# A change to a kernel

A Trainium2 kernel in raw Bass. Each change is traced through the code before it is run; then its result is given, and at the end why.

## The inputs

From the reference program:

~~~python
kernel_name = 'mk_xattn_ffn_d4_seqx_r4_a17d77'
~~~

The reference program's inputs, by name, type and shape:

~~~text
x: float32 [8, 256, 256]
ctx_1024: float32 [8, 77, 256]
fside_SxS2_0: float32 [256, 77]
L0_xattn_Wq: float32 [16, 256, 16]
L0_xattn_bq: float32 [16, 16]
L0_xattn_Wk: float32 [16, 256, 16]
L0_xattn_bk: float32 [16, 16]
L0_xattn_Wv: float32 [16, 256, 16]
L0_xattn_bv: float32 [16, 16]
L0_xattn_Wo: float32 [256, 256]
L0_xattn_bo: float32 [256]
L0_ffn_w1: float32 [1024, 256]
L0_ffn_conv_w: float32 [1024, 1, 3]
L0_ffn_conv_b: float32 [1024]
L0_ffn_w2: float32 [256, 1024]
L1_xattn_Wq: float32 [256, 256]
L1_xattn_Wk: float32 [256, 256]
L1_xattn_Wv: float32 [256, 256]
L1_xattn_Wp: float32 [256, 256]
L1_xattn_bp: float32 [256]
L1_xattn_ln_g: float32 [16]
L1_xattn_ln_b: float32 [16]
L1_ffn_in_proj_w: float32 [768, 256]
L1_ffn_in_proj_b: float32 [768]
L1_ffn_out_w: float32 [256, 256]
L1_ffn_out_b: float32 [256]
L1_ffn_gate_w: float32 [8, 256]
L1_ffn_gate_b: float32 [8]
L1_ffn_w1: float32 [8, 1024, 256]
L1_ffn_b1: float32 [8, 1024]
L1_ffn_w2: float32 [8, 256, 1024]
L1_ffn_b2: float32 [8, 256]
L1_ffn_ln1_g: float32 [256]
L1_ffn_ln1_b: float32 [256]
L1_ffn_ln2_g: float32 [256]
L1_ffn_ln2_b: float32 [256]
L2_xattn_Wq: float32 [256, 256]
L2_xattn_Wkv: float32 [256, 512]
L2_xattn_Wo: float32 [256, 256]
L2_xattn_rel_bias: float32 [32, 16]
L2_ffn_signatures_raw: float32 [64, 256]
L2_ffn_knot_values: float32 [8]
L2_ffn_temperature: float32 [1]
L2_ffn_compress_w1: float32 [256, 64]
L2_ffn_compress_b1: float32 [64]
L2_ffn_compress_w2: float32 [64, 2]
L2_ffn_compress_b2: float32 [2]
L2_ffn_spline_w1: float32 [64, 2, 16]
L2_ffn_spline_b1: float32 [64, 16]
L2_ffn_spline_w2: float32 [64, 16, 1]
L2_ffn_spline_b2: float32 [64, 1]
L2_ffn_directions: float32 [64, 256]
L2_ffn_norm_gamma: float32 [256]
L2_ffn_norm_beta: float32 [256]
L2_ffn_output_scale: float32 [1]
L3_ffn_weight: float32 [256, 256]
~~~

## The kernel

This version passes the check below. Parts that the changes do not touch are left out, as marked.

~~~python
from contextlib import ExitStack
import numpy as np
import concourse.bass as bass
from concourse import mybir
F32 = mybir.dt.float32
BF16 = mybir.dt.bfloat16
U32 = mybir.dt.uint32
ALU = mybir.AluOpType
ACT = mybir.ActivationFunctionType
AX = mybir.AxisListType
P = 128
B = 8
S = 256
T = S // P
NT = B * T
D = 256
C = D // P
S2 = 77
H = 16
# ... lines 20 to 22 left out
FF = 1024
FC = FF // P
E = 8
G = 128
NTILES = 64
NCL = 8
TPC = NTILES // NCL
GRID = 16
COMP = 64
KNOTS = 8
BUCKETS = 32
NREL = S + S2 - 1
TABLE = 3 * GRID + GRID + 1 + D
# ... lines 36 to 42 stand in the diff
    out = (rel > 0).astype(np.int32) * half
    rel = np.abs(rel)
    far = np.log(np.maximum(rel, 1).astype(np.float32) / np.float32(exact)) / np.float32(np.log(128 / exact))
    far = exact + (far * np.float32(half - exact)).astype(np.int32)
    return out + np.where(rel < exact, rel, np.minimum(far, half - 1))
PACK0 = dict(ident=P, ones=P, blk=HC, iota=NTILES,
# ... lines 49 to 51 left out
PACK1 = dict(before=P, in_w=C * 3 * D, in_b=3 * D, out_w=C * D, out_b=D, gate_w=C * E, gate_b=E, eb1=E * FC, eb2=D,
# ... lines 53 to 69 left out
    def inc(self, ins):
        ins.then_inc(self.sem, 1)
        self.n += 1
        if self.reg is None:
            self.base += 1
            self.n = 0
    def sync(self):
        value = self.base + self.n
        if self.reg is not None:
            value = self.reg * self.per + value
        self.eng.wait_ge(self.sem, value)
    def link(self, ins):
        self.inc(ins)
        self.sync()
def program(nc, pack0, pack1, pack2, x_in, ctx_in, ctxT_in, w1T_in, w2T_in, ew1_in, ew2_in, out):
    with ExitStack() as ctx:
        def sb(name, shape, dt=F32):
            return ctx.enter_context(nc.sbuf_tensor(name, shape, dt))
        def sem(name):
            return ctx.enter_context(nc.semaphore(name))
        def sems(stage, *names):
            return {"stage": stage, **{n: sem(f"{stage}_{n}") for n in names}}
        X = sb("X", [P, NT, D])
# ... lines 93 to 95 left out
        W1 = sb("W1", [P, N1])
        BIAS2 = sb("BIAS2", [P, T, H, S2])
        big = sb("big", [P, 4 * NT * D])
        scr = sb("scr", [P, 12288])
        identb = sb("identb", [P, P], BF16)
        neghalf = sb("neghalf", [P, NT * H])
        PS = ctx.enter_context(nc.psum_tensor("PS", [P, 8, 512], F32))
        assert N2 + KEEP0 <= N0, (N2 + KEEP0, N0)
        w = {}
        for tensor, pack, at in ((W0, PACK0, 0), (W1, PACK1, 0), (W0, PACK2, KEEP0)):
# ... lines 106 to 108 left out
        ident, ones, blk, iota = w["ident"], w["ones"], w["blk"], w["iota"]
        def kc(name, n):
            return w[name].rearrange("p (c n) -> p c n", c=C)
        def bank(b, n=512, at=0, parts=P):
            return PS[0:parts, b, at:at + n]
        class Cut:
            def __init__(self, tensor, at=0, end=None):
                self.t, self.at, self.end = tensor, at, end
            def __call__(self, n, parts=P, dt=F32):
                words = n if dt != BF16 else n // 2
                v = self.t[0:parts, self.at:self.at + words]
                self.at += words
                assert self.end is None or self.at <= self.end, (self.at, self.end)
                assert self.at <= self.t.shape[1], self.at
                return v.bitcast(BF16) if dt == BF16 else v
# ... lines 124 to 133 left out
        dve_chain = sem("dve_chain")
        consts_ready = sem("consts_ready")
        out_stored = sem("out_stored")
        def stage_end(eng, name):
            eng.drain().then_inc(stage_done, 1)
            eng.wait_ge(stage_done, 4 * stage_number[name])
        var_ready, rstd_ready, z_ready = (sem(n) for n in ("var_ready", "rstd_ready", "z_ready"))
        def nth(s, i):
            return i + B * NORMS.index(s["stage"])
        def ln_dve(ch, v, i, s, z, src=None):
# ... lines 144 to 172 left out
        CHUNKS = [min(P * c, HS - P) for c in range(NCH)]
# ... lines 174 to 177 left out
        for c in range(NCH):
            at, done = CHUNKS[c], (CHUNKS[c - 1] + P if c else 0)
# ... lines 180 to 186 left out
        F_END = 3 * C * FF + FC * (S + 2) + FC * 3 * P
# ... lines 188 to 199 left out
        F_END = C * FF + FC * D + (C * FF + FC * D) // 2 + FC * (S + 2) + FC * 3 * P
# ... lines 201 to 210 left out
        cut = Cut(big, C * FF + FC * D, F_END)
# ... lines 212 to 231 left out
        at_ = sems("att", "w_centered", "k_psum", "v_psum", "v_kept", "vb_zero", "vb_done", "ring_full", "ring_free",
                   "var_ready", "rstd_ready", "z_ready", "s_full", "s_free", "max_ready", "sub_ready", "p_ready",
                   "o_full", "on_ready", "ot_full", "ot_ready", "y_full", "y_done",
                   "ksq_ready", "kvar_ready", "kr_ready", "kn_ready", "kb_ready", "qsq_ready", "qvar_ready", "qr_ready", "qn_ready", "xb_ready", "vb_done_too")
        AHEAD = {0: 2, 1: 3, 2: 2}
        KR_EARLY = 4
        def extras(lay, u):
# ... lines 239 to 245 stand in the diff
            return first + ([("q", j)] if j < B else [])
        def ring_order(lay):
            if lay == 1:
                yield from (("z", 0), ("q", 0), ("z", 1), ("q", 1), ("kt", 0), ("qt", 0), ("z", 2), ("q", 2), ("kt", 1), ("qt", 1))
            else:
                yield from (("z", 0), ("q", 0), ("z", 1), ("q", 1))
            for u in range(NT):
# ... lines 253 to 258 stand in the diff
                ring[(lay_,) + key_] = len(ring)
        def ring_bank(lay, *key):
            return 4 + ring[(lay,) + key] % 2
        def PTILE(lay, u):
            return NT * lay + u
# ... lines 264 to 274 left out
        def att_dve(v, ch, lay):
            s = at_
            def stats_of(j):
                b = j % 2
                if j >= 2:
                    v.wait_ge(s["z_ready"], SAMPLE(lay, j) - 1)
                for t in range(T):
                    ch.inc(v.bn_stats(a_stats[b][:, t, :], X[:, T * j + t, :]))
                ch.sync()
                for t in range(T):
                    ch.inc(v.bn_aggr(a_mv[b][:, t, :], a_stats[b][:, t, :]))
                ch.sync()
                v.tensor_scalar(a_ve[b], a_mv[b][:, :, 1], EPS, None, ALU.add).then_inc(s["var_ready"], 1)
            def z_of(j):
                b = j % 2
                if j >= 2:
                    v.wait_ge(s["ring_full"], ring[(lay, "z", j - 2)] + 1)
                v.wait_ge(s["rstd_ready"], SAMPLE(lay, j) + 1)
# ... lines 293 to 296 left out
            def scores(u):
                t = u % T
                sc, mx = a_sc[lay][u % 3], a_mx[u % 3]
                v.wait_ge(s["s_full"], PTILE(lay, u) + 1)
                if u >= 3:
                    v.wait_ge(s["ring_full"], ring[(lay, "p", u - 3, 2)] + 1)
# ... lines 303 to 319 left out
            def normed(u):
                o3 = bank(6 + u % 2, H * (DH + 1)).rearrange("p (h d) -> p h d", h=H)
                v.wait_ge(s["o_full"], PTILE(lay, u) + 1)
                if u:
                    v.wait_ge(s["on_ready"], PTILE(lay, u))
# ... lines 325 to 327 left out
            def residual(u):
                if lay != 2:
# ... lines 330 to 335 stand in the diff
                    w3 = w[name].rearrange("p (g d) -> p g d", d=DH)
                    ch.link(v.tensor_reduce(wsum, w3, AX.X, ALU.add))
                    ch.link(v.tensor_scalar(wsum, wsum, 1.0 / DH, None, ALU.mult))
                    v.tensor_tensor(w3, w3, wsum.unsqueeze(2).broadcast_to([P, C * H, DH]), ALU.subtract).then_inc(s["w_centered"], 1)
# ... lines 340 to 343 left out
            def query_vars(j):
                v.wait_ge(s["qsq_ready"], j + 1)
                ch.link(v.tensor_reduce(a_qvar[j % 2], a_qsq.rearrange("p (g d) -> p g d", d=DH), AX.X, ALU.add))
                v.tensor_scalar(a_qvar[j % 2], a_qvar[j % 2], 1.0 / DH, EPS, ALU.mult, ALU.add).then_inc(s["qvar_ready"], 1)
# ... lines 348 to 392 left out
            for u in range(NT + 1):
                i, odd = divmod(u, 2)
# ... lines 395 to 407 left out
                if j < B:
                    if odd:
# ... lines 410 to 415 stand in the diff
            ch.link(v.tensor_reduce(a_kvar[:, n * 2 * H:(n + 1) * 2 * H],
                                    a_ksq[:, n * 2 * D:(n + 1) * 2 * D].rearrange("p (g d) -> p g d", d=DH), AX.X, ALU.add))
            v.tensor_scalar(a_kvar[:, n * 2 * H:(n + 1) * 2 * H], a_kvar[:, n * 2 * H:(n + 1) * 2 * H], 1.0 / DH, EPS,
# ... lines 419 to 421 left out
        def vb_zeroed(g, lay):
            g.memset(a_VB[lay].rearrange("p c k b d -> p (c k b d)"), 0.0).then_inc(at_["vb_zero"], 1)
        def v_ones(g, lay):
            g.memset(a_V[lay][:, :, :, DH:DH + 1].rearrange("p h b d -> p (h b) d"), 1.0).then_inc(at_["vb_zero"], 1)
        def key_rstd(g, j):
            g.wait_ge(at_["kvar_ready"], j // 2 + 1)
            g.tensor_tensor(a_kr[:, j * H:(j + 1) * H], a_kvar[:, j * H:(j + 1) * H], neghalf[0:S2, 0:H],
                            ALU.pow).then_inc(at_["kr_ready"], 1)
        def att_pool(g, lay):
# ... lines 431 to 434 left out
            def biased(j):
                bias = w["bo0" if lay == 0 else "bp1"].unsqueeze(1).broadcast_to([P, T, D])
                g.wait_ge(s["z_ready"], SAMPLE(lay, j) + 1)
                xs = X[:, T * j:T * j + T, :]
                g.tensor_tensor(xs, xs, bias, ALU.add).then_inc(s["xb_ready"], 1)
# ... lines 440 to 445 stand in the diff
            def subtracted(u):
                sc3 = a_sc[lay][u % 3].rearrange("p (h s) -> p h s", h=H)
                g.wait_ge(s["max_ready"], S_FREE(lay, u))
                g.tensor_tensor(sc3, sc3, a_mx[u % 3].unsqueeze(2).broadcast_to([P, H, S2]),
                                ALU.subtract).then_inc(s["sub_ready"], 1)
# ... lines 451 to 467 left out
            for u in range(NT):
                i, odd = divmod(u, 2)
                if lay != 1 and u + 2 < NT:
                    subtracted(u + 2)
                if lay == 1 and not odd and i + 2 < B:
                    if i + 2 >= KR_EARLY:
                        key_rstd(g, i + 2)
                    query_rstd(i + 2)
                if lay != 2 and not odd and i + 1 < B:
# ... lines 477 to 482 stand in the diff
            a.activation(a_V[lay][:, :, 2 * n:2 * n + 2, 0:DH].rearrange("p h b d -> p b h d"),
                         bank(b, parts=S2).rearrange("p (b h d) -> p b h d", b=2, h=H),
                         ACT.Copy).then_inc(s["v_kept"], 1)
        def rows_kept(a, n, b):
            s = at_
            a.wait_ge(s["k_psum"], 4 + n + 1)
            a.activation(a_k1[:, n * 2 * D:(n + 1) * 2 * D], bank(b, parts=S2), ACT.Copy)
            a.activation(a_ksq[:, n * 2 * D:(n + 1) * 2 * D], bank(b, parts=S2), ACT.Square).then_inc(s["ksq_ready"], 1)
        def att_act(a, lay):
            s = at_
            scale = {0: DH ** -0.5, 1: 1.0, 2: 1.0}[lay]
            def taken(*key):
                a.wait_ge(s["ring_full"], ring[(lay,) + key] + 1)
            def extra(kind, j):
                taken(kind, j)
# ... lines 498 to 503 stand in the diff
                            ins = a.activation(a_KB[lay][:, m, w2, j, :], bank(b, S2, m * S2), ACT.Identity,
                                               bias=a_bpar[:, w2:w2 + 1], scale=a_gpar[:, w2:w2 + 1])
                    ins.then_inc(s["ring_free"], 1)
                elif kind == "qt":
                    a.activation(a_QT[j % 2], bank(b).rearrange("p (c n) -> p c n", c=C), ACT.Identity,
                                 bias=a_gq[:, 1:2], scale=a_gq[:, 0:1]).then_inc(s["ring_free"], 1)
                elif lay == 1:
                    if j:
                        a.wait_ge(s["qvar_ready"], j)
                    a.activation(a_qsq, bank(b), ACT.Square).then_inc(s["qsq_ready"], 1)
                    a.activation(a_q1[j % 2], bank(b), ACT.Copy).then_inc(s["ring_free"], 1)
                elif lay == 0:
                    for m in range(C):
                        ins = a.activation(a_QT[j % 2][:, m, :], bank(b, S, m * S), ACT.Identity, bias=w["bq0"][:, m:m + 1])
                    ins.then_inc(s["ring_free"], 1)
                else:
                    a.activation(a_QT[j % 2], bank(b).rearrange("p (c n) -> p c n", c=C), ACT.Copy).then_inc(s["ring_free"], 1)
            def exps(u):
                a.wait_ge(s["sub_ready"], PTILE(lay, u) + 1)
                a.activation(a_sc[lay][u % 3], a_sc[lay][u % 3], ACT.Exp, scale=scale).then_inc(s["p_ready"], 1)
            def probs(u, g):
                taken("p", u, g)
                n = 4 if g < 2 else 2
                a.activation(a_PT[u % 2][:, 4 * g:4 * g + n, :], bank(ring_bank(lay, "p", u, g), n * P).rearrange("p (c n) -> p c n", c=n),
                             ACT.Copy).then_inc(s["ring_free"], 1)
            def outs(u):
                a.wait_ge(s["ot_full"], PTILE(lay, u) + 1)
                a.activation(a_OT, bank(6 + u % 2, D).rearrange("p (c n) -> p c n", c=C), ACT.Copy).then_inc(s["ot_ready"], 1)
# ... lines 532 to 538 left out
            if lay == 0:
                a.wait_ge(s["v_psum"], 6)
                a.activation(w["bo0"], bank(7, D), ACT.Copy)
                a.activation(w["bp1"], bank(7, D, D), ACT.Copy).then_inc(s["w_centered"], 1)
# ... lines 543 to 549 left out
            for u in range(NT + 1):
# ... lines 551 to 557 left out
                if u + 1 < NT:
                    exps(u + 1)
# ... lines 560 to 565 stand in the diff
                    ins = pe.matmul(bank(b, D, r * D, S2), CTXT[:, k, 2 * n + r, :], wt[:, k, :], start=(k == 0), stop=(k == C - 1))
            return ins
        def keys_made(pe, lay, n, b):
            wk = kc(f"wk{lay}", D)
# ... lines 570 to 577 left out
            ins.then_inc(at_["k_psum"], 1)
        def values_made(pe, lay, n, b):
            by_position(pe, kc(f"wv{lay}", D), b, n).then_inc(at_["v_psum"], 1)
        def att_pe(pe, lay):
# ... lines 582 to 598 left out
            def take(*key):
                n = ring[(lay,) + key]
                if n >= 2:
                    pe.wait_ge(s["ring_free"], n - 1)
                return 4 + n % 2
            def extra(kind, j):
                b = take(kind, j)
                if kind == "z":
                    pe.wait_ge(s["z_ready"], SAMPLE(lay, j) + 1)
# ... lines 608 to 613 stand in the diff
                        ins = pe.transpose(bank(b, S2, m * S2), a_k1[:, j * D + m * P:j * D + (m + 1) * P], ident[0:S2, 0:S2])
                elif kind == "qt":
                    pe.wait_ge(s["qn_ready"], j + 1)
                    for t in range(T):
                        for m in range(C):
                            at = t * D + m * P
                            ins = pe.transpose(bank(b, P, m * S + t * P), a_q1[j % 2][:, at:at + P], ident)
                else:
                    pe.wait_ge(s["ring_free"], ring[(lay, "z", j)] + 1)
                    for r in range(2):
                        for k in range(C):
                            if lay == 1:
                                ins = pe.matmul(bank(b, D, r * D), a_zT[lay][j % 2][:, k, r * P:(r + 1) * P], wq[:, k, :],
                                                start=(k == 0), stop=(k == C - 1))
                            else:
                                ins = pe.matmul(bank(b, S, r * S), wq[:, k, r * P:(r + 1) * P], a_zT[lay][j % 2][:, k, :],
                                                start=(k == 0), stop=(k == C - 1))
                ins.then_inc(s["ring_full"], 1)
            def scores(u):
                i, t = divmod(u, T)
                if t == 0:
                    pe.wait_ge(s["ring_free"], ring[(lay, "qt" if lay == 1 else "q", i)] + 1)
                if u == 0 and lay != 1:
                    pe.wait_ge(s["kb_ready"], 4 * (lay // 2) + 4)
                if lay == 1:
                    if u:
                        pe.wait_ge(s["sub_ready"], PTILE(lay, u))
# ... lines 641 to 648 left out
            def probs(u, g):
                b = take("p", u, g)
                if g == 0:
                    pe.wait_ge(s["p_ready"], PTILE(lay, u) + 1)
                for k in range(4 if g < 2 else 2):
                    at = CHUNKS[4 * g + k]
# ... lines 655 to 672 left out
            def turned(u):
                pe.wait_ge(s["on_ready"], PTILE(lay, u) + 1)
# ... lines 675 to 677 left out
            def projected(u):
                pe.wait_ge(s["ot_ready"], PTILE(lay, u) + 1)
# ... lines 680 to 706 left out
            for u in range(NT + 1):
# ... lines 708 to 717 left out
                    outputs(u, 1)
                if u >= 1:
# ... lines 720 to 725 stand in the diff
        f_w1 = cut(C * FF)
        f_w2 = cut(FC * D)
# ... lines 728 to 731 left out
        cut = Cut(scr)
# ... lines 733 to 755 left out
        ffn0 = sems("ffn0", "wsum_ready", "wsum_psum", "taps_ready", "w_ready", "wide1_ready", "zT_psum", "zT_ready", "h_psum", "g_ready", "y_psum", "silu_ready", "amax_ready", "amaxT_psum",
# ... lines 757 to 762 left out
        def ffn0_dve(v, ch):
            s = ffn0
            def stats_of(i):
                b = i % 2
                for t in range(T):
                    ch.inc(v.bn_stats(f_stats[b][:, t, :], X[:, T * i + t, :]))
                ch.sync()
                for t in range(T):
                    ch.inc(v.bn_aggr(f_mv[b][:, t, :], f_stats[b][:, t, :]))
                ch.sync()
                v.tensor_scalar(f_ve[b], f_mv[b][:, :, 1], EPS, None, ALU.add).then_inc(var_ready, 1)
# ... lines 774 to 892 left out
        def ffn0_act(a):
# ... lines 894 to 906 left out
            def silus(i, p):
# ... lines 908 to 910 left out
                for f in (2 * p, 2 * p + 1):
                    ins = a.activation(f_y[i % 2][:, f, :], bank(2 + p % 2, S, (f % 2) * S), ACT.Silu,
                                       bias=w["conv_b"][:, f:f + 1])
# ... lines 914 to 1024 left out
        cut = Cut(big)
# ... lines 1026 to 1029 left out
        cut = Cut(scr, FF * C + FC * D)
# ... lines 1031 to 1036 left out
        cut = Cut(scr)
# ... lines 1038 to 1073 left out
        cut = Cut(scr, 8192)
# ... lines 1075 to 1084 left out
        qkv = sems("qkv", "var_ready", "rstd_ready", "z_ready", "zT_psum", "zT_ready", "qkv_psum", "q_evac", "v_evac", "z_kept", "bias_psum", "bias_ready")
        samp = sems("samp", "row8_ready", "eb2_psum", "eb2_kept", "v_loaded", "prod_ready", "b_dve", "b_pe", "sub_ready", "exp_ready",
                    "vprod_ready", "d_psum", "cT_ready", "y_full", "y_taken", "var_ready", "rstd_ready", "x1_ready", "xT_psum", "xT_ready",
                    "top_ready", "texp_ready", "sel_ready", "slot_ready")
        rows_zeroed, rows_scattered = sem("rows_zeroed"), sem("rows_scattered")
        moe = sems("moe", "xT_psum", "xT_ready", "h_psum", "h_act", "h_dve", "y_psum", "y_dve", "y_sent")
# ... lines 1091 to 1093 left out
        norm2 = sems("norm2")
# ... lines 1095 to 1114 left out
            v.tensor_scalar(q_rstd, q_mv[:, :, 1], EPS, None, ALU.add).then_inc(s["var_ready"], 1)
# ... lines 1116 to 1136 left out
            g.sem_inc(s["z_kept"], 2)
            g.wait_ge(s["var_ready"], 1)
            g.tensor_tensor(q_rstd, q_rstd, neghalf[:, 0:NT], ALU.pow).then_inc(s["rstd_ready"], 1)
# ... lines 1140 to 1147 left out
            a.sem_inc(s["zT_ready"], 2)
# ... lines 1149 to 1161 left out
        def qkv_pe(pe):
            s = qkv
            in_w = kc("in_w", 3 * D)
# ... lines 1165 to 1169 left out
            pe.sem_inc(s["zT_psum"], 2)
# ... lines 1171 to 1225 left out
        def bias_products(pe, n, b):
            t, k0, kn = BIAS_PARTS[n]
            for k in range(k0, k0 + kn, 4):
                at = t * P + (S2 - 1) - k
# ... lines 1230 to 1272 left out
                v.tensor_scalar(s_ve[u % 2], s_mv[u % 2][:, 1:2], EPS, None, ALU.add).then_inc(s["var_ready"], 1)
# ... lines 1274 to 1404 left out
                g.tensor_tensor(s_rstd[u % 2], s_ve[u % 2], neghalf[:, 0:1], ALU.pow).then_inc(s["rstd_ready"], 1)
# ... lines 1406 to 1461 left out
        def samp_pe(pe):
            s = samp
            out_w, gate_w = kc("out_w", D), kc("gate_w", E)
# ... lines 1465 to 1651 left out
        def norm2_dve(v, ch):
# ... lines 1653 to 1669 left out
            def added(i):
                y = n_y[i % 2]
                v.wait_ge(rstd_ready, nth(s, i) + 1)
# ... lines 1673 to 1687 left out
        def norm2_pool(g):
            s = norm2
            def rstd_of(i):
                g.wait_ge(var_ready, nth(s, i) + 1)
                g.tensor_tensor(n_rstd[i % 2], n_ve[i % 2], neghalf[:, 0:T], ALU.pow).then_inc(rstd_ready, 1)
# ... lines 1693 to 1698 left out
        def norm2_act(a):
            values_kept(a, 2, 0, 6)
            values_kept(a, 2, 1, 7)
            for n in range(4):
                m, half = n // 2, n % 2
                a.wait_ge(at_["k_psum"], 8 + n + 1)
# ... lines 1705 to 1707 left out
                ins.then_inc(at_["kb_ready"], 1)
# ... lines 1709 to 1712 left out
        def norm2_pe(pe):
# ... lines 1714 to 1717 left out
                keys_made(pe, 2, n, n)
            for n in range(2, 4):
# ... lines 1720 to 1732 stand in the diff
        r_pick = cut(NT * NTILES)
        r_comp = cut(NT * 2).rearrange("p (n j) -> p n j", n=NT)
# ... lines 1735 to 1757 stand in the diff
            ch.inc(v.tensor_scalar(r_q, raw, 0.3, None, ALU.is_gt))
# ... lines 1759 to 1839 stand in the diff
            ch.link(v.reciprocal(r_temp, r_temp))
            ch.link(v.tensor_tensor(r_dk[:, 0:KNOTS - 1], w["knots"][:, 1:KNOTS], w["knots"][:, 0:KNOTS - 1], ALU.subtract))
            io = iota[:, 0:NCL].unsqueeze(1).broadcast_to([P, NT, NCL])
# ... lines 1843 to 1849 stand in the diff
                ch.link(v.reciprocal(g_v, g_v))
                ch.link(v.tensor_scalar(g_v, g_v, float(KNOTS - 1), None, ALU.mult))
                ch.link(v.tensor_scalar(g_low, g_v, ROUND, ROUND, ALU.add, ALU.subtract))
                ch.link(v.tensor_tensor(g_val, g_low, g_v, ALU.is_gt))
                ch.link(v.tensor_tensor(g_low, g_low, g_val, ALU.subtract))
                ch.link(v.tensor_scalar(g_low, g_low, float(KNOTS - 2), None, ALU.min))
                ch.link(v.tensor_tensor(g_in, steps, g_low.unsqueeze(2).broadcast_to(segment), ALU.is_equal))
                ch.inc(v.tensor_tensor(g_at, g_in, w["knots"][:, 0:KNOTS - 1].unsqueeze(1).broadcast_to(segment), ALU.mult))
                ch.link(v.tensor_tensor(g_in, g_in, r_dk[:, 0:KNOTS - 1].unsqueeze(1).broadcast_to(segment), ALU.mult))
                ch.inc(v.tensor_reduce(g_val, g_at, AX.X, ALU.add))
                ch.inc(v.tensor_tensor(g_v, g_v, g_low, ALU.subtract))
                ch.link(v.tensor_reduce(g_dif, g_in, AX.X, ALU.add))
                ch.link(v.tensor_tensor(g_v, g_v, g_dif, ALU.mult))
                ch.link(v.tensor_tensor(g_val, g_val, g_v, ALU.add))
                return g_val.rearrange("p (n c) -> p n c", n=NT)
            def first_max(src, onehot):
                ch.link(v.tensor_reduce(r_m, src, AX.X, ALU.max))
                ch.link(v.tensor_tensor(r_eq, src, r_m.unsqueeze(2).broadcast_to([P, NT, NCL]), ALU.is_equal))
                ch.link(v.tensor_scalar(r_eq, r_eq, -float(NCL), float(NCL), ALU.mult, ALU.add))
# ... lines 1869 to 1883 stand in the diff
        def gates_pool(g):
# ... lines 1885 to 1895 stand in the diff
        b_y = cut(T * D).rearrange("p (t d) -> p t d", t=T)
        b_xb = [cut(T * D).rearrange("p (t d) -> p t d", t=T) for _ in range(2)]
        b_ohT = cut(P)
        b_ln = {}
        for kind in "scf":
# ... lines 1901 to 1922 left out
        tail = sems("tail", "var_ready", "rstd_ready", "cz_ready",
# ... lines 1924 to 1945 left out
        def tail_dve(v, ch):
            s = tail
            w3 = kc("w3", D)
            def stats_of(kind, i, src):
                stats, mv_, ve_, rstd_ = b_ln[kind]
                for t in range(T):
                    ch.inc(v.bn_stats(stats[:, t, :], src(t)))
                ch.sync()
                for t in range(T):
                    ch.inc(v.bn_aggr(mv_[:, t, :], stats[:, t, :]))
                ch.sync()
                v.tensor_scalar(ve_, mv_[:, :, 1], EPS, None, ALU.add).then_inc(s["var_ready"], 1)
# ... lines 1958 to 2049 left out
                g.tensor_tensor(rstd_, ve_, neghalf[:, 0:T], ALU.pow).then_inc(s["rstd_ready"], 1)
# ... lines 2051 to 2092 left out
        def tail_pe(pe):
# ... lines 2094 to 2096 left out
            def turn(kind, i):
# ... lines 2098 to 2174 left out
        def out_sp(sp):
            for i in range(B):
                sp.wait_ge(tail["x_ready"], i + 1)
# ... lines 2178 to 2182 left out
        def _(sp):
# ... lines 2184 to 2190 left out
            sp.dma_start(W1[:, :], pack1).then_inc(in_w2, 16)
# ... lines 2192 to 2205 left out
        def _(g):
            g.memset(neghalf[:, :], -0.5).then_inc(consts_ready, 1)
# ... lines 2208 to 2216 left out
            stage_end(g, "qkv")
            samp_pool(g)
            stage_end(g, "samp")
            moe_pool(g)
            stage_end(g, "moe")
            norm2_pool(g)
# ... lines 2223 to 2230 stand in the diff
        @block.scalar
        def _(a):
# ... lines 2233 to 2235 left out
            stage_end(a, "att0")
# ... lines 2237 to 2241 left out
            stage_end(a, "qkv")
            samp_act(a)
            stage_end(a, "samp")
            moe_act(a)
            stage_end(a, "moe")
            norm2_act(a)
# ... lines 2248 to 2255 stand in the diff
        @block.tensor
        def _(pe):
# ... lines 2258 to 2260 left out
            stage_end(pe, "att0")
            ffn0_pe(pe)
            stage_end(pe, "ffn0")
            att_pe(pe, 1)
            stage_end(pe, "att1")
            qkv_pe(pe)
            stage_end(pe, "qkv")
            samp_pe(pe)
# ... lines 2269 to 2280 stand in the diff
        @block.vector
        def _(v):
# ... lines 2283 to 2285 left out
            ch.inc(v.tensor_copy(identb[:, :], ident))
# ... lines 2287 to 2289 left out
            stage_end(v, "ffn0")
            att_dve(v, ch, 1)
            stage_end(v, "att1")
            qkv_dve(v, ch)
            stage_end(v, "qkv")
            samp_dve(v, ch)
# ... lines 2296 to 2307 stand in the diff
def _rows(a):
    return a.reshape(-1, P, a.shape[1]).transpose(1, 0, 2).reshape(P, -1)
# ... lines 2310 to 2328 left out
def kernel(**inputs):
# ... lines 2330 to 2335 left out
    parts0 = dict(
        ident=np.eye(P, dtype=np.float32), ones=np.ones((P, P), np.float32),
# ... lines 2338 to 2347 left out
    parts1 = dict(
        before=np.triu(np.ones((P, P), np.float32), 1),
        in_w=_rows(a["L1_ffn_in_proj_w"].T), in_b=_row(a["L1_ffn_in_proj_b"]),
        out_w=_rows(a["L1_ffn_out_w"].T), out_b=_row(a["L1_ffn_out_b"]),
# ... lines 2352 to 2360 left out
    parts2 = dict(
# ... lines 2362 to 2365 left out
        cb1=_pad(a["L2_ffn_compress_b1"][:, None]), cw2=_pad(a["L2_ffn_compress_w2"]), cb2=_all(a["L2_ffn_compress_b2"]),
# ... lines 2367 to 2375 left out
    args, sent = [], {}
    for name, array in arrays.items():
        sent[name] = np.ascontiguousarray(array)
        args.append(nc.dram_tensor(name, array.shape, F32, kind="ExternalInput").ap())
    args.append(nc.dram_tensor("out", (B, S, D), F32, kind="ExternalOutput").ap())
# ... lines 2381 to 2383 left out
~~~

## The check

Each version is built for the chip and then run in the instruction-level simulator with its race detector on. The run must end, and the outputs must be finite and agree with the reference within bounds. A version can fail by a data race, a semaphore race, a deadlock, NaN or inf, wrong values, a read of memory that it has not written, or a refusal by the build. The simulator fills memory that was never written with NaN and refuses most reads of bytes that still belong to an earlier tile. The race detector takes semaphore waits and drains, with what follows from them, as order. Queue order serves between TensorE's matmuls and transposes, except in the row-tile case below; on another engine it does not order a compute instruction's write after an earlier compute instruction's read, whatever the distance. It also counts as data races, when nothing orders them, two engines on one PSUM bank and 32-partition quadrant, reads included; two matmuls from different row tiles of one tiling mode into one bank and quadrant; and two Pool instructions in which different Q7 cores both read or both write the same 16 partitions, the cores being counted from each operand's start partition. A wait on an engine's compute instruction covers its earlier compute instructions. Most reads of SBUF or PSUM bytes last written under another tensor's name are refused, padding included.

## Change 1, to the kernel above

~~~diff
--- before.py
+++ after.py
@@ -36,7 +36,7 @@
 EPS = 1e-5
 ROUND = 1.5 * 2.0 ** 23
 NORMS = ("ffn0", "norm2", "spline", "ctx3", "ffn3")
-STAGES = ("att0", "ffn0", "att1", "qkv", "samp", "moe", "norm2", "att2", "route", "gates", "tail")
+STAGES = ("att0", "ffn0", "att1", "qkv", "samp", "moe", "norm2", "att2", "gates", "tail")
 def relative_bucket(rel):
     half = BUCKETS // 2
     exact = half // 2
@@ -239,7 +239,8 @@
             i, odd = divmod(u, 2)
             j = i + AHEAD[lay]
             if lay != 1:
-                return [("q" if odd else "z", j)] if j < B else []
+                early = [("q" if odd else "z", j)] if j < B else []
+                return early + ([("rs" if odd else "rz", i - 2)] if lay == 2 and i >= 2 else [])
             if not odd:
                 return [("z", j)] if j < B else []
             first = [("kt", j - 1), ("qt", j - 1)] if j - 1 < B else []
@@ -253,6 +254,9 @@
                 for g in range(3):
                     yield ("p", u, g)
                 yield from extras(lay, u)
+            if lay == 2:
+                for u in range(NT, NT + 4):
+                    yield from extras(lay, u)
         ring = {}
         for lay_ in range(3):
             for key_ in ring_order(lay_):
@@ -330,6 +334,23 @@
                     v.wait_ge(s["xb_ready"], SAMPLE(lay, u // T) + 1)
                 v.wait_ge(s["y_full"], PTILE(lay, u) + 1)
                 v.tensor_tensor(X[:, u, :], bank(6 + u % 2, D, D), X[:, u, :], ALU.add).then_inc(s["y_done"], 1)
+            def row_stats(k):
+                v.wait_ge(s["y_done"], PTILE(2, 2 * k + 1) + 1)
+                if k >= 2:
+                    v.wait_ge(route["z_kept"], k - 1)
+                for t in range(T):
+                    ch.inc(v.bn_stats(r_stats[k % 2][:, t, :], X[:, T * k + t, :]))
+                ch.sync()
+                for t in range(T):
+                    ch.inc(v.bn_aggr(r_mv[k % 2][:, t, :], r_stats[k % 2][:, t, :]))
+                ch.sync()
+                v.tensor_scalar(r_ve[k % 2], r_mv[k % 2][:, :, 1], EPS, None, ALU.add).then_inc(route["var_ready"], 1)
+            def row_normed(k):
+                v.wait_ge(route["rstd_ready"], k + 1)
+                for t in range(T):
+                    ins = v.tensor_scalar(r_Z[:, T * k + t, :], X[:, T * k + t, :], r_mv[k % 2][:, t, 0:1], r_rstd[k % 2][:, t:t + 1],
+                                          ALU.subtract, ALU.mult)
+                ins.then_inc(route["z_kept"], 1)
             def centered():
                 v.wait_ge(in_ffn, 48)
                 for name, wsum in zip(("wk1", "wq1"), a_wsum):
@@ -410,6 +431,13 @@
                         z_of(j)
                     else:
                         stats_of(j)
+                if lay == 2 and u >= 2:
+                    if not odd:
+                        row_stats(i - 1)
+                    elif u >= 3:
+                        row_normed(i - 1)
+            if lay == 2:
+                row_normed(B - 1)
         def key_vars(v, ch, n):
             s = at_
             v.wait_ge(s["ksq_ready"], n + 1)
@@ -440,6 +468,9 @@
             def rstd_of(j):
                 g.wait_ge(s["var_ready"], SAMPLE(lay, j) + 1)
                 g.tensor_tensor(a_rstd[j % 2], a_ve[j % 2], neghalf[:, 0:T], ALU.pow).then_inc(s["rstd_ready"], 1)
+            def row_rstd(k):
+                g.wait_ge(route["var_ready"], k + 1)
+                g.tensor_tensor(r_rstd[k % 2], r_ve[k % 2], neghalf[:, 0:T], ALU.pow).then_inc(route["rstd_ready"], 1)
             def query_rstd(j):
                 g.wait_ge(s["qvar_ready"], j + 1)
                 g.tensor_tensor(a_qr[j % 2], a_qvar[j % 2], neghalf[:, 0:T * H], ALU.pow).then_inc(s["qr_ready"], 1)
@@ -477,6 +508,10 @@
                     biased(i + 1)
                 if not odd and i + AHEAD[lay] + 1 < B:
                     rstd_of(i + AHEAD[lay] + 1)
+                if lay == 2 and not odd and i >= 1:
+                    row_rstd(i - 1)
+            if lay == 2:
+                row_rstd(B - 1)
         def values_kept(a, lay, n, b):
             s = at_
             a.wait_ge(s["v_psum"], 4 * lay + n + 1 + (2 if lay else 0))
@@ -498,6 +533,11 @@
                 b = ring_bank(lay, kind, j)
                 if kind == "z":
                     a.activation(a_zT[lay][j % 2], bank(b).rearrange("p (c n) -> p c n", c=C), ACT.Copy).then_inc(s["ring_free"], 1)
+                elif kind == "rz":
+                    a.activation(r_zT[j % 2], bank(b).rearrange("p (c n) -> p c n", c=C), ACT.Copy).then_inc(s["ring_free"], 1)
+                elif kind == "rs":
+                    a.activation(r_SC[:, T * j:T * j + T, :], bank(b, T * NS, S).rearrange("p (t k) -> p t k", t=T), ACT.Copy)
+                    a.activation(r_h[:, j * S:(j + 1) * S], bank(b, S, 0, COMP), ACT.Copy).then_inc(s["ring_free"], 1)
                 elif kind == "kt":
                     for m in range(C):
                         for w2 in range(2):
@@ -560,6 +600,10 @@
                 if u < NT:
                     for kind, j in extras(lay, u):
                         extra(kind, j)
+            if lay == 2:
+                for u in range(NT, NT + 4):
+                    for kind, j in extras(lay, u):
+                        extra(kind, j)
         def by_position(pe, wt, b, n):
             for r in range(2):
                 for k in range(C):
@@ -608,6 +652,20 @@
                     for t in range(T):
                         for c in range(C):
                             ins = pe.transpose(bank(b, P, c * S + t * P), a_z[lay][j % 2][:, t, c * P:(c + 1) * P], ident)
+                elif kind == "rz":
+                    pe.wait_ge(route["z_kept"], j + 1)
+                    for t in range(T):
+                        for c in range(C):
+                            ins = pe.transpose(bank(b, P, c * S + t * P), r_Z[:, T * j + t, c * P:(c + 1) * P], ident)
+                elif kind == "rs":
+                    pe.wait_ge(s["ring_free"], ring[(lay, "rz", j)] + 1)
+                    cw1 = kc("cw1", COMP)
+                    for k in range(C):
+                        pe.matmul(bank(b, S, 0, COMP), cw1[:, k, :], r_zT[j % 2][:, k, :], start=(k == 0), stop=(k == C - 1))
+                    for t in range(T):
+                        for k in range(C):
+                            ins = pe.matmul(bank(b, NS, S + t * NS), r_zT[j % 2][:, k, t * P:(t + 1) * P], r_sigT[:, k, :],
+                                            start=(k == 0), stop=(k == C - 1))
                 elif kind == "kt":
                     pe.wait_ge(s["kn_ready"], j + 1)
                     for m in range(C):
@@ -720,6 +778,10 @@
                     projected(u - 1)
                 if u < NT:
                     outputs(u, 2).then_inc(s["o_full"], 1)
+                    for kind, j in extras(lay, u):
+                        extra(kind, j)
+            if lay == 2:
+                for u in range(NT, NT + 4):
                     for kind, j in extras(lay, u):
                         extra(kind, j)
         cut = Cut(big)
@@ -1720,13 +1782,14 @@
                 pe.wait_ge(at_["v_kept"], 8 + n - 1)
                 values_made(pe, 2, n, 6 + n % 2)
             pe.wait_ge(rows_zeroed, 16 * 9)
+            pe.wait_ge(route["sigT_ready"], 1)
             for n in range(len(BIAS_PARTS)):
                 if BIAS_BANKS[n] == 0:
                     pe.wait_ge(at_["kb_ready"], 8)
                 bias_products(pe, n, BIAS_BANKS[n])
         NS = NCL + NTILES
-        cut = Cut(big)
-        r_Z = cut(NT * D).rearrange("p (n d) -> p n d", n=NT)
+        r_Z = big[:, F_END:F_END + NT * D].rearrange("p (n d) -> p n d", n=NT)
+        cut = Cut(big, 0, F_END)
         g_v, g_low, g_val, g_dif = (cut(NT * NCL) for _ in range(4))
         g_in, g_at = (cut(NT * NCL * (KNOTS - 1)).rearrange("p (n k) -> p n k", k=KNOTS - 1) for _ in range(2))
         r_OH = cut(NT * NTILES).rearrange("p (n c l) -> p n c l", n=NT, c=NCL)
@@ -1735,23 +1798,23 @@
         r_ohc, r_ohl, r_eq, r_sel = (cut(NT * NCL).rearrange("p (n c) -> p n c", n=NT) for _ in range(4))
         r_m = cut(NT)
         r_ix = cut(NT)
-        cut = Cut(scr)
+        cut = Cut(W1, P, P + PACK1["in_w"] + PACK1["in_b"] + PACK1["out_w"])
+        r_SC = cut(NT * NS).rearrange("p (n k) -> p n k", n=NT)
+        r_sigT = cut(C * NS).rearrange("p (c n) -> p c n", c=C)
+        r_cs = cut(C * NCL).rearrange("p (c n) -> p c n", c=C)
+        r_q, r_ql = (W1[0:NTILES, cut.at + n * D:cut.at + (n + 1) * D] for n in range(2))
         r_zT = [cut(C * S).rearrange("p (c s) -> p c s", c=C) for _ in range(2)]
         r_stats = [cut(T * 6).rearrange("p (t s) -> p t s", t=T) for _ in range(2)]
         r_mv = [cut(T * 2).rearrange("p (t s) -> p t s", t=T) for _ in range(2)]
         r_ve = [cut(T) for _ in range(2)]
         r_rstd = [cut(T) for _ in range(2)]
-        r_q = cut(D, parts=NTILES)
-        r_ql = cut(D, parts=NTILES)
-        r_sigT = cut(C * NS).rearrange("p (c n) -> p c n", c=C)
-        r_cs = cut(C * NCL).rearrange("p (c n) -> p c n", c=C)
-        r_h = [cut(S, parts=COMP) for _ in range(2)]
+        r_h = sb("r_h", [COMP, B * S])[:, :]
         r_temp = csmall(1)
         r_dk = csmall(KNOTS)
-        route = sems("route", "sig_ready", "sig_psum", "sigT_ready", "var_ready", "rstd_ready", "zT_psum", "zT_ready", "z_kept",
-                     "h_psum", "h_ready", "comp_psum", "cp_ready")
+        route = sems("route", "sig_ready", "sig_psum", "sigT_ready", "var_ready", "rstd_ready", "z_kept",
+                     "h_ready", "comp_psum", "cp_ready")
         gates = sems("gates", "arg_ready", "exp_ready")
-        def route_dve(v, ch):
+        def signatures_dve(v, ch):
             s = route
             v.wait_ge(in_w2, 32)
             raw = w["sig"][0:NTILES, :]
@@ -1759,81 +1822,32 @@
             ch.link(v.tensor_scalar(r_ql, raw, -0.3, None, ALU.is_lt))
             v.tensor_tensor(r_q, r_q, r_ql, ALU.subtract).then_inc(s["sig_ready"], 1)
             v.wait_ge(s["sig_psum"], 1)
-            sig_ps = bank(0, C * NTILES)
+            sig_ps = bank(4, C * NTILES)
             ch.link(v.tensor_reduce(r_cs, sig_ps.rearrange("p (c n l) -> p c n l", c=C, n=NCL), AX.X, ALU.add))
             ch.inc(v.tensor_copy(r_sigT[:, :, NCL:NS], sig_ps.rearrange("p (c n) -> p c n", c=C)))
             ch.link(v.tensor_scalar(r_sigT[:, :, 0:NCL], r_cs, 0.0, None, ALU.is_gt))
             ch.link(v.tensor_scalar(r_cs, r_cs, 0.0, None, ALU.is_lt))
             v.tensor_tensor(r_sigT[:, :, 0:NCL], r_sigT[:, :, 0:NCL], r_cs, ALU.subtract).then_inc(s["sigT_ready"], 1)
-            def stats_of(i):
-                for t in range(T):
-                    ch.inc(v.bn_stats(r_stats[i % 2][:, t, :], X[:, T * i + t, :]))
-                ch.sync()
-                for t in range(T):
-                    ch.inc(v.bn_aggr(r_mv[i % 2][:, t, :], r_stats[i % 2][:, t, :]))
-                ch.sync()
-                v.tensor_scalar(r_ve[i % 2], r_mv[i % 2][:, :, 1], EPS, None, ALU.add).then_inc(s["var_ready"], 1)
-            stats_of(0)
-            stats_of(1)
-            for i in range(B):
-                v.wait_ge(s["rstd_ready"], i + 1)
-                for t in range(T):
-                    ins = v.tensor_scalar(r_Z[:, T * i + t, :], X[:, T * i + t, :], r_mv[i % 2][:, t, 0:1], r_rstd[i % 2][:, t:t + 1],
-                                          ALU.subtract, ALU.mult)
-                ins.then_inc(s["z_kept"], 1)
-                if i + 2 < B:
-                    v.wait_ge(s["z_kept"], i + 1)
-                    stats_of(i + 2)
+        def signatures_pe(pe):
+            s = route
+            pe.wait_ge(s["sig_ready"], 1)
+            for c in range(C):
+                ins = pe.transpose(bank(4, NTILES, c * NTILES), r_q[:, c * P:(c + 1) * P], ident[0:NTILES, 0:NTILES])
+            ins.then_inc(s["sig_psum"], 1)
+        def compressed_act(a):
+            s = route
+            a.activation(r_h, r_h, ACT.Gelu, bias=w["cb1"][0:COMP, :]).then_inc(s["h_ready"], 1)
+        def compressed_pe(pe):
+            s = route
+            pe.wait_ge(s["h_ready"], 1)
+            for n in range(NT):
+                ins = pe.matmul(bank(3, 2, 2 * n), r_h[:, n * P:(n + 1) * P], w["cw2"][0:COMP, :], start=True, stop=True)
+            ins.then_inc(s["comp_psum"], 1)
+        def compressed_dve(v):
+            s = route
             v.wait_ge(s["comp_psum"], 1)
             cb2 = w["cb2"].unsqueeze(1).broadcast_to([P, NT, 2])
             v.tensor_tensor(r_comp, bank(3, NT * 2).rearrange("p (n j) -> p n j", n=NT), cb2, ALU.add).then_inc(s["cp_ready"], 1)
-        def route_pool(g):
-            s = route
-            for i in range(B):
-                g.wait_ge(s["var_ready"], i + 1)
-                g.tensor_tensor(r_rstd[i % 2], r_ve[i % 2], neghalf[:, 0:T], ALU.pow).then_inc(s["rstd_ready"], 1)
-        def route_act(a):
-            s = route
-            for i in range(B):
-                a.wait_ge(s["zT_psum"], i + 1)
-                a.activation(r_zT[i % 2], bank(0).rearrange("p (c n) -> p c n", c=C), ACT.Copy).then_inc(s["zT_ready"], 1)
-                a.wait_ge(s["h_psum"], i + 1)
-                a.activation(r_h[i % 2], bank(1 + i % 2, S, 0, COMP), ACT.Gelu, bias=w["cb1"][0:COMP, :]).then_inc(s["h_ready"], 1)
-            a.wait_ge(s["cp_ready"], 1)
-            a.activation(r_comp, r_comp, ACT.Tanh)
-        def route_pe(pe):
-            s = route
-            cw1 = kc("cw1", COMP)
-            pe.wait_ge(s["sig_ready"], 1)
-            for c in range(C):
-                ins = pe.transpose(bank(0, NTILES, c * NTILES), r_q[:, c * P:(c + 1) * P], ident[0:NTILES, 0:NTILES])
-            ins.then_inc(s["sig_psum"], 1)
-            pe.wait_ge(s["sigT_ready"], 1)
-            def compressed(i):
-                pe.wait_ge(s["h_ready"], i + 1)
-                for t in range(T):
-                    ins = pe.matmul(bank(3, 2, 2 * (T * i + t)), r_h[i % 2][:, t * P:(t + 1) * P], w["cw2"][0:COMP, :], start=True, stop=True)
-                return ins
-            for i in range(B):
-                pe.wait_ge(s["z_kept"], i + 1)
-                if i:
-                    pe.wait_ge(s["zT_ready"], i)
-                for t in range(T):
-                    for c in range(C):
-                        ins = pe.transpose(bank(0, P, c * S + t * P), r_Z[:, T * i + t, c * P:(c + 1) * P], ident)
-                ins.then_inc(s["zT_psum"], 1)
-                if i:
-                    compressed(i - 1)
-                pe.wait_ge(s["zT_ready"], i + 1)
-                for k in range(C):
-                    ins = pe.matmul(bank(1 + i % 2, S, 0, COMP), cw1[:, k, :], r_zT[i % 2][:, k, :], start=(k == 0), stop=(k == C - 1))
-                ins.then_inc(s["h_psum"], 1)
-                for t in range(T):
-                    n = T * i + t
-                    for k in range(C):
-                        ins = pe.matmul(bank(4 + n // 4, NS, (n % 4) * NS), r_zT[i % 2][:, k, t * P:(t + 1) * P], r_sigT[:, k, :],
-                                        start=(k == 0), stop=(k == C - 1))
-            compressed(B - 1).then_inc(s["comp_psum"], 1)
         def gates_dve(v, ch):
             s = gates
             ch.link(v.tensor_scalar(r_temp, w["temp"], 1e-6, None, ALU.add))
@@ -1843,7 +1857,7 @@
             segment = [P, NT * NCL, KNOTS - 1]
             steps = iota[:, 0:KNOTS - 1].unsqueeze(1).broadcast_to(segment)
             def calibrated(scores, turn):
-                args = g_v.rearrange("p (b t c) -> p b t c", b=4, t=4) if turn == 0 else g_v.rearrange("p (n c) -> p n c", n=NT)
+                args = g_v.rearrange("p (n c) -> p n c", n=NT)
                 v.tensor_scalar(args, scores, r_temp, -87.0, ALU.mult, ALU.max).then_inc(s["arg_ready"], 1)
                 v.wait_ge(s["exp_ready"], turn + 1)
                 ch.link(v.tensor_scalar(g_v, g_v, 1.0, None, ALU.add))
@@ -1869,15 +1883,13 @@
                 ch.link(v.tensor_tensor(r_eq, r_eq, io, ALU.add))
                 ch.link(v.tensor_reduce(r_ix, r_eq, AX.X, ALU.min))
                 ch.link(v.tensor_tensor(onehot, io, r_ix.unsqueeze(2).broadcast_to([P, NT, NCL]), ALU.is_equal))
-            SC4 = PS[:, 4:8, 0:4 * NS].rearrange("p b (t k) -> p b t k", t=4)
-            first_max(calibrated(SC4[:, :, :, 0:NCL], 0), r_ohc)
+            v.wait_ge(at_["ring_free"], ring[2, "rs", B - 1] + 1)
+            first_max(calibrated(r_SC[:, :, 0:NCL], 0), r_ohc)
             pick = r_pick.rearrange("p (n c l) -> p n c l", n=NT, c=NCL)
-            for n in range(4):
-                ch.inc(v.tensor_tensor(pick[:, 4 * n:4 * n + 4, :, :],
-                                       SC4[:, n, :, NCL:NS].rearrange("p t (c l) -> p t c l", c=NCL),
-                                       r_ohc[:, 4 * n:4 * n + 4, :].unsqueeze(3).broadcast_to([P, 4, NCL, TPC]), ALU.mult))
-            ch.sync()
+            ch.link(v.tensor_tensor(pick, r_SC[:, :, NCL:NS].rearrange("p n (c l) -> p n c l", c=NCL),
+                                    r_ohc.unsqueeze(3).broadcast_to([P, NT, NCL, TPC]), ALU.mult))
             ch.link(v.tensor_reduce(r_sel, pick.rearrange("p n c l -> p n l c"), AX.X, ALU.add))
+            compressed_dve(v)
             first_max(calibrated(r_sel, 1), r_ohl)
             ch.link(v.tensor_tensor(r_OH, r_ohc.unsqueeze(3).broadcast_to([P, NT, NCL, TPC]),
                                     r_ohl.unsqueeze(2).broadcast_to([P, NT, NCL, TPC]), ALU.mult))
@@ -1885,11 +1897,14 @@
             pass
         def gates_act(a):
             s = gates
+            compressed_act(a)
             for turn in range(2):
                 a.wait_ge(s["arg_ready"], turn + 1)
                 a.activation(g_v, g_v, ACT.Exp, scale=-1.0).then_inc(s["exp_ready"], 1)
+            a.wait_ge(route["cp_ready"], 1)
+            a.activation(r_comp, r_comp, ACT.Tanh)
         def gates_pe(pe):
-            pass
+            compressed_pe(pe)
         cut = Cut(scr)
         b_hh, b_h2 = (cut(T * GRID).rearrange("p (t g) -> p t g", t=T) for _ in range(2))
         b_mag = cut(T)
@@ -2223,8 +2238,6 @@
             stage_end(g, "norm2")
             att_pool(g, 2)
             stage_end(g, "att2")
-            route_pool(g)
-            stage_end(g, "route")
             gates_pool(g)
             stage_end(g, "gates")
             tail_pool(g)
@@ -2248,8 +2261,6 @@
             stage_end(a, "norm2")
             att_act(a, 2)
             stage_end(a, "att2")
-            route_act(a)
-            stage_end(a, "route")
             gates_act(a)
             stage_end(a, "gates")
             tail_act(a)
@@ -2269,12 +2280,11 @@
             stage_end(pe, "samp")
             moe_pe(pe)
             stage_end(pe, "moe")
+            signatures_pe(pe)
             norm2_pe(pe)
             stage_end(pe, "norm2")
             att_pe(pe, 2)
             stage_end(pe, "att2")
-            route_pe(pe)
-            stage_end(pe, "route")
             gates_pe(pe)
             stage_end(pe, "gates")
             tail_pe(pe)
@@ -2296,12 +2306,11 @@
             stage_end(v, "samp")
             moe_dve(v, ch)
             stage_end(v, "moe")
+            signatures_dve(v, ch)
             norm2_dve(v, ch)
             stage_end(v, "norm2")
             att_dve(v, ch, 2)
             stage_end(v, "att2")
-            route_dve(v, ch)
-            stage_end(v, "route")
             gates_dve(v, ch)
             stage_end(v, "gates")
             tail_dve(v, ch)
~~~

### Trace

1. Hunks in order.
   - `STAGES` loses `"route"`.
   - `extras` and `ring_order` gain layer-2 entries `("rz", j)` and `("rs", j)`, plus four turns u = 16..19.
   - DVE gains `row_stats` and `row_normed`; Pool gains `row_rstd`.
   - ACT and PE gain the `rz` and `rs` branches and a tail loop (PSUM banks 4 and 5).
   - `norm2_pe` waits on `sigT_ready`.
   - `r_Z` moves to `big[:, F_END:...]`, the gate buffers to `big` from 0, the route buffers into `W1` from P, and `r_h` to a tensor of its own.
   - `route_*` is split into `signatures_*` (before norm2) and `compressed_*` (in gates). `gates_dve` reads `r_SC` in SBUF.
   - The engine programs drop the route calls.

2. Stage counting. `stage_end` waits `4 * stage_number[name]`. The route call leaves Pool, ACT, PE and DVE alike, so each stage still collects four increments. Any SP use of a stage name is left out.

3. Ring contents. For layer 2, u=4 gives i=2: `z 4`, `rz 0`. u=5 gives `q 4`, `rs 0`. u=14 gives `rz 5` and u=15 gives `rs 5`; j = 9 there, so z and q are absent. u = 16..19 gives `rz 6, rs 6, rz 7, rs 7`. All eight samples appear once. PE and ACT both walk `extras` inside the loop and then the tail, the order in which `ring_order` numbers them. Layer 2 is numbered last, so the counts of layers 0 and 1 do not move. Each new entry makes one `ring_full` increment at the common end of `extra`, and one `ring_free`: for `rs` it is on the second activation only. Counts balance.

4. Could the DVE block on a row that needs later work? `row_stats(k)` runs at u=2k+2 and waits for `y_done` of tile 2k+1. The loop runs to `NT + 1`, which fits `residual(u - 1)` at turn u, although that call is in left-out lines. k=0 is at u=2, k=3 at u=8, k=7 at u=16. `row_normed(k)` follows at u=2k+3, for k=0..6, and k=7 comes after the loop. Pool does `row_rstd(i - 1)` at u=2i: k=0 at u=2, k=6 at u=14, then 7 at the end. Before k=0, Pool passes `subtracted(4)` and `rstd_of(4)`. The DVE's `z_of` at the odd turn waits for that same `rstd_of`, so `row_normed` one line later needs nothing further ahead.

5. PE side. `rz j` sits at u=2j+4 and needs `row_normed(j)` from DVE turn 2j+3. `z (i+2)` at PE turn 2i serves a similar distance. By then PE has issued `projected(2j+2)` and `outputs` of 2j+4, so the DVE turn 2j+3 has its inputs as far as printed. In the tail, `rz 7` waits for `row_normed(7)`, which needs `residual(15)`; `projected(15)` is at u=16, before the tail. `rs j` waits for `ring_free` of `rz j`, and ACT reaches that in its own tail. No cycle shows.

6. Buffer reuse over k=2 against k=0. `r_mv[0]` is rewritten after `v.wait_ge(route["z_kept"], k - 1)`, that is 1, which covers `row_normed(0)`. `r_ve[0]` was read by Pool, and `row_normed(0)` waited for `rstd_ready` 1 before the rewrite. `r_rstd[0]` is rewritten by Pool after `var_ready` 3, which lies behind that `z_kept` wait. `r_stats[0]` has the `ch.sync()` after `bn_aggr`. k=7 follows k=5 likewise. `var_ready` follows the second sync, so the means are complete when read.

7. `r_zT[j % 2]`: ACT writes j=2 after `taken("rz", 2)`. PE issues `rz 2` after `rs 0`, and a wait on an engine's compute instruction covers its earlier compute instructions. The reads by `rs 0` are therefore closed. The `rs` branch reads after `ring_free` of its `rz`.

8. PSUM of `rs`. Compression fills partitions 0..63, columns 0..255; signatures fill columns 256..327 and 328..399, below 512. The second group's `start` could disturb the first. The Trainium skill's PSUM page says a first matmul clears bits over the bank, not data, and the compression group has finished, so nothing accumulates wrongly. All contractions use 128 rows, so no second row tile enters. ACT reads both parts after `ring_full`, and the next user of the bank waits `ring_free`.

9. Does `r_q` overlap `r_zT`? `r_q, r_ql = (W1[0:NTILES, cut.at + n * D:...] ...)` does not advance `cut.at`, so yes. `r_q` is read by PE transposes before `sig_psum`, and `r_ql` by the DVE before `sig_ready`. `r_zT` is first written in att2, behind `stage_end` of norm2. The overlay is ordered. Size: 1152+144+16+1024+24+8+4+4 = 2376 words, against 1536+768+512 = 2816.

10. Is that part of `W1` dead? It holds `in_w`, `in_b` and `out_w`; the printed uses are in `qkv_pe` and `samp_pe`, and signatures start after moe's barrier. Any other use in left-out lines cannot be checked. `w["sig"]` is guarded by `in_w2` 32, and PE gets `cw1` through `sigT_ready`, which follows that wait.

11. `r_Z`: both `F_END` expressions give 11280 (6144+2064+3072). 11280+4096 = 15376, within 16384. Whether layer 2 keeps an attention buffer above `F_END` is in left-out cuts; the visible attention cut is bounded by `F_END` from above. This stays open. Gate buffers end near 5000 words, inside `F_END`, and are written after att2's barrier.

12. Signatures use bank 4. The norm2 matmuls printed before the new wait use banks 0..3 (keys) and 6, 7 (values), and `pe.wait_ge(route["sigT_ready"], 1)` precedes the bias products. The DVE's reads of bank 4 come before `sigT_ready`. PE waits `sig_ready` first and the DVE then waits `sig_psum`; no cycle.

13. Gates. ACT applies Gelu in place to `r_h`, wholly written by eight `rs` copies before the att2 barrier. PE then writes bank 3 columns 0..31, and `compressed_dve` waits `comp_psum`. ACT's Tanh waits `cp_ready` only after both Exp turns, and the DVE signals `cp_ready` before raising turn 1, so they do not block. The layout is n*P columns per tile, matching j*S + t*P. `r_SC[:, :, NCL:NS]` is [P,16,64], split 8 by 8 against `r_ohc`; shapes agree. `ring[2, "rs", B - 1]` is the stored tuple key.

14. Space and legality. `r_h` adds 8 KiB per partition; the total cannot be formed because the pack sizes are partly left out. Pool touches only SBUF, and all new DVE operands start at partition 0. `NS` and `route` are bound before the engine functions run.

15. Weighing. No printed line fails. The riskiest new access is the reuse of `r_mv`, `r_ve` and `r_rstd` across DVE and Pool, closed by `v.wait_ge(route["z_kept"], k - 1)`. The open risk is a live buffer under `r_Z` or in `W1`. The forecast is a pass.

Verdict before the run: it passes the check (chance of passing: 77 in 100).

### Result

The version passed the check. It also gave the right result on a Trainium2 chip.

## Why change 1 passed

A near version failed with a data race:

~~~text
PsumBankConflict: PSUM bank conflict (core 0): PE WRITE(PS) and the earlier DVE READ(PS) both use PSUM bank 4, partitions 0-31, and nothing orders them: the earlier instruction is DVE instruction #1203 and engine PE is only synchronized with DVE instructions through #1201.
Prior Instruction I-11083 : DVE TensorCopy wait:S[dve_chain]>=534 out=[dt.float32@W1_set+1288:[[4916, 128], [72, 2], [1, 64]]] in=[dt.float32@PS_set+2048:[[4096, 128], [1, 128]]]  update:S[dve_chain]++1
[cut]
~~~

From that version to this one:

~~~diff
--- before.py
+++ after.py
@@ -1783,4 +1783,5 @@
                 values_made(pe, 2, n, 6 + n % 2)
             pe.wait_ge(rows_zeroed, 16 * 9)
+            pe.wait_ge(route["sigT_ready"], 1)
             for n in range(len(BIAS_PARTS)):
                 if BIAS_BANKS[n] == 0:
~~~

The change moves the signature work ahead of `norm2`, with its transposes going to `bank(4, NTILES, c * NTILES)`. The DVE then reads bank 4 twice: the `tensor_reduce` into `r_cs` and the `tensor_copy` into `r_sigT[:, :, NCL:NS]`. `norm2_pe` follows on PE with no stage barrier between, and its bias products go to `BIAS_BANKS[n]`, whose values are not printed.

The line that keeps it right is `pe.wait_ge(route["sigT_ready"], 1)`. The DVE raises `sigT_ready` on its last signature instruction, after `ch.link` has waited for both reads, so PE enters the bias loop with bank 4 free.

Without that line the message names a PE write against the DVE `TensorCopy` on bank 4, partitions 0-31. Its shape, two groups of 64 columns at row stride 72, is `r_sigT[:, :, NCL:NS]` with `NS` = 72. PE was synchronized with the DVE only through #1201, while the copy is #1203. The PE instruction is not named; a bias product is likely, since the wait precedes those.

The rule is in the message and in the Trainium skill's PSUM page: two engines on one bank and quadrant collide, reads included.

The trace in hindsight. Step 12 decided it: it names bank 4, the wait before the bias products, and the DVE reads that come before `sigT_ready`. Step 15 ranks another access, the `r_mv` reuse, as riskiest; the near version broke at step 12's place.

Step 11 holds in "Gate buffers end near 5000 words": `g_v` to `g_dif` take 512, `g_in` and `g_at` 1792, `r_OH` and `r_pick` 2048, `r_comp` 32, `r_ohc`, `r_ohl`, `r_eq` and `r_sel` 512, `r_m` and `r_ix` 32, which is 4928, and every one of these cuts is printed.

Steps 2, 10, 11 and 14 rested on left-out lines. The pass settles for the simulator that no live buffer lay under `r_Z` or the `W1` span, and that space sufficed; the chip run gave the right result.

To carry over. When work using a PSUM bank is moved ahead of another stage without a barrier, check that the next engine to write that bank waits for the last read of it, here through a semaphore raised after the DVE's reads.
